# A change to a kernel

A Trainium2 kernel in raw Bass. Each change is traced through the code before it is run; then its result is given, and at the end why.

## The inputs

The reference program's inputs, by name, type and shape:

~~~text
x: float32 [12500, 32]
src: int32 [400000]
dst: int32 [400000]
edge_attr_32: float32 [400000, 32]
L0_gnn_w1_W: float32 [32, 32]
L0_gnn_w1_b: float32 [32]
L0_gnn_w2_W: float32 [32, 32]
L0_gnn_w2_b: float32 [32]
L0_gnn_a: float32 [1, 32]
L2_gnn_W1: float32 [96, 64]
L2_gnn_b1: float32 [64]
L2_gnn_W2: float32 [64, 32]
L2_gnn_b2: float32 [32]
~~~

## The kernel

This version passes the check below. Parts that the changes do not touch are left out, as marked.

~~~python
import concourse.bass as bass
from concourse import mybir
from contextlib import ExitStack
P = 128
N_NODES, N_EDGES, FEAT, HID = 12500, 400000, 32, 64
NH = -(-N_NODES // P)
N_PAD = NH * P
TILES = N_EDGES // P
SUB = 32
BLOCK = 512
N_BLOCKS = -(-(TILES + N_NODES - 1) // BLOCK)
SLOTS = N_BLOCKS * BLOCK
SLOT_COLS = SLOTS // P
PAIR = 2 * SUB
CHUNK = 512
LANES = CHUNK // P
GROUPS = 4
CHUNKS = -(-N_EDGES // CHUNK)
GROUP_CHUNKS = -(-CHUNKS // GROUPS)
GROUP_EDGES = GROUP_CHUNKS * CHUNK
E_PAD = GROUPS * GROUP_EDGES
ATTEND_STEPS, COUNT_SUBS = 4, 10
COUNTED_PAIRS = GROUP_CHUNKS // ATTEND_STEPS * COUNT_SUBS // 2
QUARTER = N_EDGES // GROUPS
STAGES = 3
GROUP = P
N_GROUPS = SLOTS // GROUP
GROUP_PAIRS = GROUP // PAIR
SPLIT_AT = 24
WINDOW = BLOCK // P
# ... lines 31 to 40 left out
READY = [min(N_BLOCKS, -(-(TILES + P * (h + 1)) // BLOCK)) for h in range(NH)]
# ... lines 42 to 45 left out
f32, bf16, i32, u8 = mybir.dt.float32, mybir.dt.bfloat16, mybir.dt.int32, mybir.dt.uint8
# ... lines 47 to 56 left out
def prepare_constants(nc, sb, sem, pb, D, S):
    zeros = sb("zeros", [P, NH * PAIR // 4], f32)
    ones_i = sb("ones_i", [P, 1], i32)
    theta = sb("theta", [P, 25], i32)
    theta_t = sb("theta_t", [P, 25], i32)
    tile_head_cols = -(-(TILES - 1) // P)
    src_pad = sb("src_pad", [P, LANES], i32)
    dst_run = TILES
    dst_sb = sb("dst_sb", [P, dst_run + 1], i32)
# ... lines 66 to 80 left out
    with nc.Block() as block:
        @block.sync
        def _(sp):
# ... lines 84 to 102 left out
            pad = (E_PAD - N_EDGES) // P
            sp.dma_start(D.keep[N_EDGES:E_PAD].rearrange("(p i) -> p i", p=P), zero_bf[:, 0:pad]).then_inc(flags_stored, 16)
            sp.dma_start(D.neg[N_EDGES:E_PAD].rearrange("(p i) -> p i", p=P), zero_bf[:, 0:pad]).then_inc(flags_stored, 16)
# ... lines 106 to 108 left out
        def _(act):
            act.wait_ge(zeroed, 1)
            act.dma_start(D.slot_flags[:].rearrange("(p i) o -> p (i o)", p=P),
                          zeros[:, 0:(SLOTS + P) // P].bitcast(i32)).then_inc(flags_zero, 16)
            for s in range(COUNTED_PAIRS, SLOTS // PAIR):
                act.dma_start(D.matrix[s], zeros[:].bitcast(u8)[:, 0:NH * PAIR]).then_inc(rest_zero, 16)
            act.wait_ge(rest_zero, 16 * (SLOTS // PAIR - COUNTED_PAIRS))
        @block.gpsimd
        def _(pool):
# ... lines 118 to 124 left out
            pg.iota(S.node_id[:], pattern=[[P, NH]], base=0, channel_multiplier=1,
# ... lines 126 to 134 left out
            pg.affine_select(out=S.before[:], in_=S.before[:], compare_op=ALU.is_gt, fill=0.0,
# ... lines 136 to 151 left out
        def _(dve):
            nc.vector.memset(zeros[:], 0.0)
            nc.vector.memset(zero_bf[:], 0.0).then_inc(zeroed, 1)
            nc.vector.memset(dst_sb[:, 0:1], -1).then_inc(zeroed, 1)
            nc.vector.memset(S.src_all, 0).then_inc(zeroed, 1)
            dve.wait_ge(dst_loaded, 32)
            nc.vector.tensor_tensor(keep[:], dst_sb[:, 1:dst_run + 1], dst_sb[:, 0:dst_run],
                                    ALU.is_equal).then_inc(keep_made, 1)
            dve.wait_ge(keep_made, 1)
            nc.vector.tensor_scalar(neg[:], keep[:], 1.0, -NEG, ALU.subtract, ALU.mult).then_inc(neg_made, 1)
            dve.wait_ge(made, 2)
            nc.vector.tensor_copy(S.ident_bf[:], S.ident[:])
def prepare_slots_and_nodes(nc, sb, sem, pb, D, S):
    C, B = SLOT_COLS, SLOT_BATCH
# ... lines 166 to 177 left out
    flags = sb("flags", [C, P], i32)
# ... lines 179 to 184 left out
    tile_idx = sb("tile_idx", [P, C], i32)
    edges = sb("edges", [P, 2, B, 2 * P], i32)
# ... lines 187 to 190 left out
    node_i = sb("node_i", [P, 2, C], i32)
    node_key = sb("node_key", [P, 2, C], bf16)
    per_node = sb("per_node", [P, 2, NH], f32)
    slot_row = sb("slot_row", [C, P], f32)
    node_row = sb("node_row", [C, P], u8)
    group_node = sb("group_node", [C, 1], f32)
# ... lines 197 to 202 stand in the diff
    p_node = pb("p_node", [P, 512], f32)
    p_w = p_a[0:FEAT, 384:384 + 3 * FEAT].rearrange("k (b f) -> k b f", f=FEAT)
    pad_zero = sem("nodes_pad_zeroed")
    x_loaded = sem("nodes_x_loaded")
    w_loaded = sem("nodes_w_loaded")
# ... lines 208 to 222 left out
    keys_turned = sem("slots_keys_turned")
    keys_kept = sem("slots_keys_kept")
    tallied = sem("slots_tally_step")
    tallies_made = sem("slots_tallies_made")
    tallies_added = sem("slots_tallies_added")
# ... lines 228 to 233 stand in the diff
        ins.then_inc(v, 1)
        nc.vector.wait_ge(v, steps[0])
        return steps[0]
    marks = {}
    def tally_tiles(batch):
# ... lines 239 to 244 left out
    with nc.Block() as block:
        @block.vector
        def _(dve):
# ... lines 248 to 252 left out
            nc.vector.tensor_scalar(a_neg[:], a_col[:].to_broadcast([FEAT, FEAT]), -1.0, None, ALU.mult).then_inc(a_made, 1)
# ... lines 254 to 260 left out
            link(nc.vector.tensor_tensor_scan(out=run[:], data0=ones[0:C], data1=flags_f[:], initial=0.0,
                                              op0=ALU.mult, op1=ALU.add))
# ... lines 263 to 265 left out
            link(nc.vector.tensor_tensor(slot_node[:], slot_row[:], whole[:], ALU.subtract))
            link(nc.vector.tensor_copy(group_node[:], slot_node[:, 0:1]))
            link(nc.vector.tensor_scalar(slot_node[:], slot_node[:], group_node[:], None, ALU.subtract))
            nc.vector.tensor_scalar(group_goes_on[:], flags_f[:, 0:1], COUNT_UNIT, None, ALU.mult)
            nc.vector.tensor_copy(node_row[:, 1:P], slot_node[:, 0:P - 1])
            marks["node_row"] = link(nc.vector.tensor_copy(node_row[:, 0:1], slot_node[:, P - 1:P]))
            marks["node_two"] = link(nc.vector.tensor_copy(node_two[:].rearrange("c t w -> c w t"),
# ... lines 273 to 276 left out
            link(nc.vector.tensor_tensor(node_of[:], S.slot_id[:], tile_of[:], ALU.subtract))
            marks["tile_idx"] = link(nc.vector.tensor_copy(tile_idx[:], tile_of[:]))
            link(nc.vector.tensor_copy(node_i[:, 0], node_of[:]))
            link(nc.vector.tensor_scalar(node_i[:, 1], node_i[:, 0], 7, None, ALU.logical_shift_right))
            link(nc.vector.tensor_scalar(node_i[:, 1], node_i[:, 1], 1, None, ALU.add))
            link(nc.vector.tensor_scalar(node_i[:, 0], node_i[:, 0], 127, None, ALU.bitwise_and))
            link(nc.vector.tensor_copy(node_key[:, 0], node_i[:, 1]))
            link(nc.vector.tensor_copy(node_key[:, 1], node_i[:, 0]))
            base = steps[0]
            for batch in range(N_BATCHES):
# ... lines 287 to 295 left out
                nc.vector.tensor_scalar(dst, src, 7, None, ALU.logical_shift_right).then_inc(v, 1)
                nc.vector.tensor_reduce(count[:, at], match, AX.X, ALU.add).then_inc(tallied, 1)
                dve.wait_ge(v, batch * 4 + (base + 2))
                nc.vector.scalar_tensor_tensor(key_hi[:], dst, 1.0, match, ALU.add, ALU.mult).then_inc(v, 1)
                nc.vector.tensor_scalar(src, src, 127, None, ALU.bitwise_and).then_inc(v, 1)
# ... lines 301 to 310 left out
                nc.vector.tensor_tensor(slot_hi[:, :, 1], slot_hi[:, :, 0],
                                        count[:, at].unsqueeze(2).to_broadcast([P, B, NH]), ALU.mult).then_inc(tallies_made, 1)
            steps[0] = base + 4 * N_BATCHES
            dve.wait_ge(tallies_added, N_BATCHES)
            marks["per_node"] = link(nc.vector.tensor_copy(per_node[:].rearrange("p w h -> p (w h)"), p_node[:, 0:2 * NH]))
            dve.wait_ge(summed, 2)
            before = p_a[:, 0:2 * NH].rearrange("p (w h) -> p w h", w=2)
            of_column = p_a[:, 2 * NH:4 * NH].rearrange("p (w h) -> p w h", w=2)
            for w in range(2):
                last = link(nc.vector.tensor_tensor_scan(out=S.stat[:, w], data0=ones[:, 0:NH], data1=of_column[:, w], initial=0.0,
                                                         op0=ALU.mult, op1=ALU.add))
            link(nc.vector.tensor_tensor(S.stat[:], S.stat[:], of_column, ALU.subtract))
# ... lines 323 to 328 stand in the diff
                pe.wait_ge(emptied, i * 4)
                pe.wait_ge(x_staged, i + 1)
                for j in range(STEP):
                    last = nc.tensor.transpose(p_x[0:FEAT].rearrange("f b e -> f (b e)")[:, j * P:(j + 1) * P], x_step[:, j, :], S.ident[:])
                last.then_inc(x_turned, 1)
# ... lines 334 to 347 left out
            pe.wait_ge(v, marks["node_two"])
# ... lines 349 to 375 left out
            pe.wait_ge(v, marks["per_node"])
# ... lines 377 to 381 left out
        def _(act):
# ... lines 383 to 397 left out
            def list_first_sources():
                src_of = S.src_all[:, 0:E_PAD // P].rearrange("p (g c j) -> p g c j", g=GROUPS, j=LANES)
# ... lines 400 to 406 left out
            for i in range(N_BATCHES):
# ... lines 408 to 414 left out
                for n, key in enumerate((S.key_hi, S.key_lo)):
                    act.wait_ge(keys_turned, 2 * i + n + 1)
                    nc.scalar.copy(key[:, i * B * P:(i + 1) * B * P],
                                   p_keys[:].rearrange("p b e -> p (b e)")[:, 0:B * P]).then_inc(keys_kept, 1)
                if not is_last:
# ... lines 420 to 425 stand in the diff
            sp.dma_start(w_nat[:, 1, :], D.w1_W[:, :]).then_inc(w_loaded, 16)
            sp.dma_start(a_col[:], D.a[:, :].rearrange("o k -> k o"), allow_slow_non_contiguous=True).then_inc(w_loaded, 16)
            sp.dma_start(w_all[FEAT:FEAT + 1, 0, :], D.w2_b[:].unsqueeze(0)).then_inc(w_loaded, 16)
            sp.dma_start(w_all[FEAT:FEAT + 1, 2, :], D.w1_b[:].unsqueeze(0)).then_inc(w_loaded, 16)
            slot_rows = D.slot_flags[:].rearrange("v o -> (v o)")
# ... lines 431 to 434 left out
            sp.wait_ge(v, marks["node_row"])
# ... lines 436 to 450 left out
        def _(pool):
            nc.gpsimd.iota(slot_row[:], pattern=[[1, P]], base=0, channel_multiplier=P,
                           allow_small_or_imprecise_dtypes=True).then_inc(row_made, 1)
            pool.wait_ge(v, marks["tile_idx"])
            for c in range(C):
                batch = c // B
                if batch >= 2 and c % B == 0:
                    pool.wait_ge(keys_made, batch - 1)
                nc.gpsimd.indirect_dma_start(out=edges[:, batch % 2, c % B, :], out_offset=None, in_=D.edge_table[:, :],
                                             in_offset=rows_of(tile_idx[:, c:c + 1])).then_inc(gathered[batch % 2], 16)
            pool.wait_ge(keys_made, N_BATCHES)
            pool.wait_ge(S.first_listed, 2)
            pool.wait_ge(table_stored, 16 * NODE_STEPS)
            for g in range(GROUPS):
# ... lines 465 to 515 stand in the diff
    HALF = LANES // 2
    ring, rows = S.ring, S.rows
    pack = sb("pack", [P, 2, LANES, 2, GROUPS, FEAT], f32)
    neg = sb("neg0", [P, 2, CHUNK], bf16)
    peak = sb("peak", [P, 2, CHUNK + 1], f32)
    args = sb("args", [P, 2, 2, CHUNK], f32)
# ... lines 522 to 531 left out
    stage = sb("stage", [P, STAGES, NH, PAIR], u8)
    p_val = pb("p_val", [P, CHUNK], f32)
    p_score = pb("p_score", [P, CHUNK], f32)
    p_back = pb("p_back", [P, CHUNK], f32)
    p_num = p_back[:, 0:HALF * P].rearrange("p (j f) -> p j f", f=P)
    p_stat = p_back[:, HALF * P:HALF * P + 2 * LANES * GROUPS].rearrange("p (w j g) -> p w j g", w=2, g=GROUPS)
    p_decay = pb("p_decay", [P, CHUNK], f32)
    counts = pb("counts", [P, 2, 2, 512], f32)
# ... lines 540 to 563 left out
    SHARE = [range(t * COUNT_SUBS // ATTEND_STEPS, (t + 1) * COUNT_SUBS // ATTEND_STEPS) for t in range(ATTEND_STEPS)]
# ... lines 565 to 578 left out
    with nc.Block() as block:
        @block.gpsimd
        def _(pool):
            def gather(i, t):
                _, u, n = step_of(i, t)
                before = n if isinstance(n, int) else pool.snap(pool.to_reg(n))
                pool.wait_ge(S.first_listed, 2)
                pool.wait_ge(packed[u], before)
                pool.wait_ge(listed[u], before)
                for g in range(GROUPS):
                    for j in range(LANES):
                        nc.gpsimd.indirect_dma_start(out=rows[:, u, g, j, :], out_offset=None, in_=D.table0[:, :],
                                                     in_offset=rows_of(ring[:, u, g, j:j + 1])).then_inc(gathered[u], 16)
            for t in range(1, ATTEND_STEPS):
                gather(0, t)
            with pool.Fori(1, TURNS) as i:
                for t in range(ATTEND_STEPS):
                    gather(i, t)
        @block.tensor
        def _(pe):
# ... lines 599 to 632 left out
            def one(i, t, is_last):
                for m in SHARE[t]:
# ... lines 635 to 642 left out
        def _(dve):
# ... lines 644 to 648 left out
            def compare(i, m):
                s, u, n = sub_of(i, m)
                dve.wait_ge(paired, s * 2 + 2)
                dve.wait_ge(counted[u], n * QUARTERS)
                for hots, ramp, two, width in ((hot_hi, S.ramp_hi, key2_hi, NH), (hot_lo, S.ramp_lo, key2_lo, P)):
                    for first in range(0, SUB, PIECE):
                        piece = slice(first, first + PIECE)
                        last = nc.vector.tensor_tensor(
                            hots[:, u, piece].rearrange("p v (h t) -> p v h t", t=2),
                            ramp[:].rearrange("p (h t) -> p h t", t=2).unsqueeze(1).to_broadcast([P, PIECE, width // 2, 2]),
                            two[:, u, piece].unsqueeze(2).to_broadcast([P, PIECE, width // 2, 2]), ALU.is_equal)
                    last.then_inc(hot, 1)
            def scan_scores(i, t):
                c, u, n = step_of(i, t)
                dve.wait_ge(v, c * V)
                dve.wait_ge(back[u], n)
                dve.wait_ge(flagged[u], n * 16 + 16)
                dve.wait_ge(turned[u], n + 1)
                nc.vector.tensor_tensor_scan(out=peak[:, u, 1:], data0=neg[:, u], data1=p_score[:],
                                             initial=peak[:, u, 0:1], op0=ALU.add, op1=ALU.max).then_inc(v, 1)
                dve.wait_ge(v, c * V + 1)
                nc.vector.tensor_tensor(args[:, u, 0], peak[:, u, 0:CHUNK], neg[:, u], ALU.add).then_inc(v, 1)
                nc.vector.tensor_tensor(args[:, u, 1], p_score[:], peak[:, u, 1:], ALU.subtract)
                dve.wait_ge(v, c * V + 2)
                nc.vector.tensor_tensor(args[:, u, 0], args[:, u, 0], peak[:, u, 1:], ALU.subtract).then_inc(exponents, 1)
                nc.vector.tensor_copy(peak[:, 1 - u, 0:1], peak[:, u, CHUNK:]).then_inc(v, 1)
            def scan_sums(i, t):
                c, u, n = step_of(i, t)
                dve.wait_ge(scanned, c * 2)
                dve.wait_ge(weighed, c + 1)
                nc.vector.tensor_tensor(value[:], weight[:, u], p_val[:], ALU.mult).then_inc(used[u], 1)
                nc.vector.tensor_tensor_scan(out=den[:, u], data0=p_decay[:], data1=weight[:, u],
                                             initial=den[:, 1 - u, CHUNK - 1:], op0=ALU.mult, op1=ALU.add).then_inc(scanned, 1)
                dve.wait_ge(used[u], n + 1)
# ... lines 683 to 692 stand in the diff
        def _(act):
            src_after = S.src_all[:, 2 * LANES:2 * LANES + E_PAD // P].rearrange("p (g c j) -> p g c j", g=GROUPS, j=LANES)
            def pair_keys(first, u):
                for two, key in ((key2_hi, S.key_hi), (key2_lo, S.key_lo)):
                    nc.scalar.copy(two[:, u], key[:, bass.ds(first, SUB)].unsqueeze(2).to_broadcast([P, SUB, 2])).then_inc(paired, 1)
# ... lines 698 to 712 left out
            def keep_counts(i, m):
                s, u, n = sub_of(i, m)
                act.wait_ge(hot, s * 2)
                pair_keys(s * SUB + SUB, 1 - u)
                w = m // 2 % STAGES
                act.wait_ge(pair_stored[w], (i * pairs_on[w] + m // 2 // STAGES) * 16)
                for r in range(QUARTERS):
                    act.wait_ge(counted[u], n * QUARTERS + (r + 1))
                    at = u * SUB + r * SLOTS_Q
                    nc.scalar.copy(stage[:, w, :, at:at + SLOTS_Q].rearrange("p h (b v) -> p h b v", b=2),
                                   counts[:, r % 2, :, 0:4 * NH].rearrange("p b (v h) -> p h b v", h=NH)).then_inc(staged[r % 2], 1)
            def weigh(i, t):
                c, u, n = step_of(i, t)
                act.wait_ge(exponents, c + 1)
                act.wait_ge(scanned, c * 2)
                nc.scalar.activation(p_decay[:], args[:, u, 0], ACT.Exp)
                nc.scalar.activation(weight[:, u], args[:, u, 1], ACT.Exp).then_inc(weighed, 1)
            def put_out(i, t):
# ... lines 731 to 733 left out
                nc.scalar.copy(out[:, u, :, 0:HALF, 0:FEAT],
                               p_num.rearrange("p j (g f) -> p g j f", g=GROUPS)).then_inc(half_emptied, 1)
                nc.scalar.copy(out[:, u, :, :, FEAT:Y0_ROW],
                               p_stat.rearrange("p w j g -> p g j w")).then_inc(half_emptied, 1)
                act.wait_ge(back[u], n + 1)
# ... lines 739 to 747 stand in the diff
                keep_counts(i, SHARE[t][-1])
                put_out(i, t)
            load_flags(0, 0)
            pack_rows(0, 0)
            pair_keys(0, 0)
            over_steps(act, one)
        @block.sync
        def _(sp):
            sp.wait_ge(begun, 1)
            with sp.Fori(0, TURNS) as i:
# ... lines 758 to 761 left out
                for t in range(ATTEND_STEPS):
                    for m in SHARE[t]:
                        if m % 2:
# ... lines 765 to 767 left out
                            sp.dma_start(D.matrix[bass.ds(i * PAIRS + m // 2, 1), :, :].rearrange("s p x -> p (s x)"),
                                         stage[:, w].rearrange("p h v -> p (h v)")).then_inc(pair_stored[w], 16)
# ... lines 770 to 779 left out
def normalize(dve, link, T, S, out, cols, nth):
    T, square, mean, spread = T[:, cols], S.square[:, cols], S.stat[:, 0, cols], S.stat[:, 1, cols]
    link(dve.tensor_reduce(mean, T, AX.X, ALU.add))
    link(dve.tensor_scalar(mean, mean, 1.0 / FEAT, None, ALU.mult))
    link(dve.tensor_tensor(T, T, over_features(mean), ALU.subtract))
    link(dve.tensor_tensor(square, T, T, ALU.mult))
    link(dve.tensor_reduce(spread, square, AX.X, ALU.add))
    dve.tensor_scalar(spread, spread, 1.0 / FEAT, EPS, ALU.mult, ALU.add).then_inc(S.root_go, 1)
    dve.wait_ge(S.root_done, nth)
    link(dve.reciprocal(mean, spread))
    return link(dve.tensor_tensor(out[:, cols], T, over_features(mean), ALU.mult))
def take_root(nc, act, S, cols, nth):
    act.wait_ge(S.root_go, nth)
    nc.scalar.activation(S.stat[:, 1, cols], S.stat[:, 1, cols], ACT.Sqrt).then_inc(S.root_done, 1)
def finish_attention(nc, sb, sem, pb, D, S):
    S.square = sb("square_finish_attention", [P, NH, FEAT], f32)
    last = sb("last", [P, NH, Y0_ROW], f32)
    cut = sb("cut", [P, GROUPS - 1, Y0_ROW], f32)
    cut_dst = sb("cut_dst", [P, GROUPS - 1, 2], i32)
    cut_dst_f = sb("cut_dst_f", [P, GROUPS - 1, 2], f32)
    top = sb("top", [P, NH], f32)
# ... lines 801 to 809 left out
    steps, sided = [0], []
    def link(ins):
        steps[0] += 1
        ins.then_inc(v, 1)
        nc.vector.wait_ge(v, steps[0])
        return steps[0]
    with nc.Block() as block:
        @block.sync
        def _(sp):
            for g in range(GROUPS - 1):
                e = (g + 1) * GROUP_EDGES - 1
                sp.dma_start(cut[:, g, :], D.scan0[e:e + 1, :].to_broadcast([P, Y0_ROW])).then_inc(cuts, 16)
                sp.dma_start(cut_dst[:, g, :], D.dst[e:e + 2].unsqueeze(0).to_broadcast([P, 2])).then_inc(cuts, 16)
        @block.gpsimd
        def _(pool):
            for h in range(NH):
                nc.gpsimd.indirect_dma_start(out=last[:, h, :], out_offset=None, in_=D.scan0[:, :],
                                             in_offset=rows_of(S.last_edge[:, h:h + 1])).then_inc(gathered[h // SLICE], 16)
        @block.vector
        def _(dve):
            dve.wait_ge(cuts, 32 * (GROUPS - 1))
            link(nc.vector.tensor_copy(cut_dst_f[:], cut_dst[:]))
            for g in range(GROUPS - 1):
                link(nc.vector.tensor_scalar(other[:], S.node_id[:], cut_dst_f[:, g, 0:1], None, ALU.is_equal))
                link(nc.vector.scalar_tensor_tensor(other[:], S.node_id[:], cut_dst_f[:, g, 1:2], other[:], ALU.is_equal, ALU.mult))
                link(nc.vector.tensor_scalar(other[:], other[:], 1.0, -NEG, ALU.subtract, ALU.mult))
# ... lines 836 to 840 left out
            for n, cols in enumerate(STRETCHES):
# ... lines 842 to 847 left out
                sided.append(link(nc.vector.tensor_tensor(side[:, :, cols], side[:, :, cols],
                                                          top[:, cols].unsqueeze(1).to_broadcast([P, GROUPS, many]), ALU.subtract)))
                dve.wait_ge(weighed, n + 1)
                own, sums, whole = side[:, GROUPS - 1, cols], S.work[:, cols], total[:, cols]
                link(nc.vector.tensor_tensor(whole, ends[:, :, FEAT], own, ALU.mult))
                link(nc.vector.tensor_tensor(sums, ends[:, :, 0:FEAT], over_features(own), ALU.mult))
                for g in range(GROUPS - 1):
                    link(nc.vector.scalar_tensor_tensor(whole, side[:, g, cols], cut[:, g, FEAT:FEAT + 1], whole, ALU.mult, ALU.add))
                    link(nc.vector.tensor_tensor(part[:, cols], over_features(side[:, g, cols]),
                                                 cut[:, g, 0:FEAT].unsqueeze(1).to_broadcast([P, many, FEAT]), ALU.mult))
                    link(nc.vector.tensor_tensor(sums, sums, part[:, cols], ALU.add))
                link(nc.vector.reciprocal(one, whole))
                link(nc.vector.tensor_tensor(one, one, S.has_edges[:, cols], ALU.mult))
                link(nc.vector.tensor_tensor(sums, sums, over_features(one), ALU.mult))
# ... lines 862 to 864 left out
        def _(act):
            for n, cols in enumerate(STRETCHES):
                act.wait_ge(v, sided[n])
                nc.scalar.activation(side[:, :, cols], side[:, :, cols], ACT.Exp).then_inc(weighed, 1)
                take_root(nc, act, S, cols, n + 1)
def propagate(nc, sb, sem, pb, D, S, name, turn, before, after):
    ROUNDS = 3
    raw = sb("raw", [P, RAW_BUFFERS, GROUP_PAIRS, NH * PAIR], u8)
    part = sb("part", [P, 2, NH, 2, GROUP // 2], u16)
# ... lines 874 to 876 left out
    mask = sb("mask", [P, 2, GROUP], f32)
    added = sb("added", [P, 2, FEAT], f32)
    whole = sb("whole", [P, LANES, FEAT], f32)
    p_dense = pb("p_dense", [P, RAW_BUFFERS, 512], f32)
    p_whole = pb("p_whole", [P, RAW_BUFFERS, 512], f32)
# ... lines 882 to 889 left out
    begin, end = READY[0], N_BLOCKS
    columns = {j: slice(READY.index(j), READY.index(j) + READY.count(j)) for j in range(begin, end + 1)}
    offset = columns[begin + 1].start - (begin + 1) * WINDOW
    assert all(columns[j] == slice(j * WINDOW + offset, j * WINDOW + offset + WINDOW) for j in range(begin + 1, end))
    early = columns[end - 1].start
# ... lines 895 to 912 left out
    def root_of(j):
        return j + (first_root + 1 - begin)
    def normalized_until(j):
        return j + (turn * many + 1 - begin)
    def raw_ready(eng, k, b, u, q):
        _, uses, pairs = place_of(k, b, u)
# ... lines 919 to 929 left out
    def widen_on_dve(k, b, u):
# ... lines 931 to 934 left out
        nc.vector.tensor_scalar(bits[:, :, :, 0], pairs_of, 255, None, ALU.bitwise_and)
        nc.vector.tensor_scalar(bits[:, :, :, 1], pairs_of, 8, None, ALU.logical_shift_right).then_inc(widened[1][u], 1)
    with nc.Block() as block:
        @block.sync
        def _(sp):
            with sp.Fori(first, first + ROUNDS) as k:
                with sp.Fori(0, N_BLOCKS) as b:
                    for u in range(LANES):
                        uses = sp.snap(sp.to_reg(k * N_BLOCKS + b))
                        sp.wait_ge(S.tables_done, 1)
                        for q in range(len(SIDES)):
                            sp.wait_ge(widened[q][u], uses)
                        sp.dma_start(raw[:, u], D.matrix[bass.ds(b * (LANES * GROUP_PAIRS) + u * GROUP_PAIRS, GROUP_PAIRS), :, :]
                                     .rearrange("s p x -> p s x")).then_inc(loaded[u], 16)
        @block.scalar
        def _(act):
            def keep_sums(k, b, u):
# ... lines 952 to 956 left out
                if u == LANES - 1:
                    act.wait_ge(kept, n + 1)
                    act.dma_start(D.slot_sums[bass.ds(b * BLOCK, BLOCK), :].rearrange("(p j) f -> p (j f)", j=LANES),
                                  whole[:].rearrange("p j f -> p (j f)")).then_inc(stored, 16)
            def root(j):
                act.wait_ge(S.root_go, root_of(j))
                spread_of = S.stat[:, 1, columns_of(j)]
                nc.scalar.activation(spread_of, spread_of, ACT.Sqrt).then_inc(S.root_done, 1)
# ... lines 965 to 996 left out
            with act.Fori(1, begin + 2) as b:
                of_block(k, b)
            of_block(k, begin + 2, done=begin)
            with act.Fori(begin + 3, N_BLOCKS - 1) as b:
# ... lines 1001 to 1003 left out
            for j in (end - 2, end - 1, end):
# ... lines 1005 to 1009 left out
        def _(pe):
            def spread_sums(k, b, u):
                n, uses, _ = place_of(k, b, u)
                pe.wait_ge(S.tables_done, 1)
# ... lines 1014 to 1065 left out
        def _(dve):
            steps = [0]
            def stepping(count):
                done = [0]
                def step(ins):
                    done[0] += 1
                    ins.then_inc(v, 1)
                    dve.wait_ge(v, count + done[0])
                return step
            def counted(many_steps):
                step = stepping(steps[0])
                steps[0] += many_steps
                return step
            def take_high(k, cols, step):
                x, parts = S.x[:, cols], split_of(k)[:, cols]
                if before is not None:
                    step(nc.vector.tensor_tensor(x, x, over_features(before[:, cols]), ALU.mult))
                step(nc.vector.tensor_copy(parts[:, :, 0, :], x))
            def take_middle(k, cols, step):
                x, parts = S.x[:, cols], split_of(k)[:, cols]
                step(nc.vector.tensor_tensor(x, x, parts[:, :, 0, :], ALU.subtract))
                step(nc.vector.tensor_copy(parts[:, :, 1, :], x))
            def take_low(k, cols, step):
                x, parts = S.x[:, cols], split_of(k)[:, cols]
                step(nc.vector.tensor_tensor(x, x, parts[:, :, 1, :], ALU.subtract))
# ... lines 1091 to 1096 left out
            def take(k, j, step):
# ... lines 1098 to 1100 left out
                step(nc.vector.tensor_tensor(x, x, over_features(after[:, cols]), ALU.mult))
                step(nc.vector.scalar_tensor_tensor(work, x, 0.25, work, ALU.mult, ALU.add))
# ... lines 1103 to 1105 left out
            def average(j, step):
                work, mean = S.work[:, columns_of(j)], S.stat[:, 0, columns_of(j)]
                step(nc.vector.tensor_reduce(mean, work, AX.X, ALU.add))
                step(nc.vector.tensor_scalar(mean, mean, 1.0 / FEAT, None, ALU.mult))
            def center(j, step):
                work, mean = S.work[:, columns_of(j)], S.stat[:, 0, columns_of(j)]
                step(nc.vector.tensor_tensor(work, work, over_features(mean), ALU.subtract))
                step(nc.vector.tensor_tensor(square[:, 0:width_of(j)], work, work, ALU.mult))
            def vary(j, step):
                variance = S.stat[:, 1, columns_of(j)]
                step(nc.vector.tensor_reduce(variance, square[:, 0:width_of(j)], AX.X, ALU.add))
                nc.vector.tensor_scalar(variance, variance, 1.0 / FEAT, EPS, ALU.mult, ALU.add).then_inc(S.root_go, 1)
# ... lines 1118 to 1122 left out
            def finish(j, step):
                cols = columns_of(j)
                mean, variance = S.stat[:, 0, cols], S.stat[:, 1, cols]
                dve.wait_ge(S.root_done, root_of(j))
                step(nc.vector.reciprocal(mean, variance))
                nc.vector.tensor_tensor(S.x[:, cols], S.work[:, cols], over_features(mean), ALU.mult).then_inc(normalized, 1)
            def add_group(k, b, u):
# ... lines 1130 to 1133 left out
                nc.vector.tensor_scalar(mask[:, u % 2], rows[:, numbers], S.node_col[:, column], 1.0 / COUNT_UNIT, ALU.is_equal, ALU.mult)
# ... lines 1135 to 1139 left out
                nc.vector.scalar_tensor_tensor(added[0:1, u % 2], whole[0:1, (u - 1) % LANES], goes_on[:, column],
                                               added[0:1, u % 2], ALU.mult, ALU.add).then_inc(carried[u], 1)
# ... lines 1142 to 1144 left out
            def until_first_sums(k):
# ... lines 1146 to 1151 left out
                with dve.Fori(1, begin + 1) as b:
                    for u in range(LANES):
                        one(k, b, u)
            def round_of(k):
# ... lines 1156 to 1166 left out
                block(begin + 1, counted(each))
                with dve.Fori(begin + 2, N_BLOCKS) as b:
                    block(b, stepping(b * each + (steps[0] - (begin + 2) * each)))
                steps[0] += (N_BLOCKS - 2 - begin) * each
                widen_on_dve(k + 1, 0, 1)
                for j in (end - 1, end):
                    take_and_split(k, j, counted(each))
            def last_round(k):
                def block(b, step):
# ... lines 1176 to 1178 left out
                    if not (isinstance(b, int) and b == begin + 1):
# ... lines 1180 to 1190 left out
                block(begin + 1, counted(TAKE + CENTER))
                block(begin + 2, counted(each))
                with dve.Fori(begin + 3, N_BLOCKS - 1) as b:
                    block(b, stepping(b * each + (steps[0] - (begin + 3) * each)))
                steps[0] += (N_BLOCKS - 4 - begin) * each
                block(N_BLOCKS - 1, counted(each))
                finish(end - 2, counted(FINISH))
                take_and_center(k, end - 1, counted(TAKE + CENTER))
                finish(end - 1, counted(FINISH))
                take_and_center(k, end, counted(TAKE + CENTER))
                finish(end, counted(FINISH))
            start = counted(2 + 2 * SPLIT)
            start(nc.vector.memset(whole[:], 0.0))
            start(nc.vector.tensor_scalar(S.work[:], S.x[:], 1.25, None, ALU.mult))
# ... lines 1205 to 1212 left out
        def _(pool):
            def spread_rows(j):
                pool.wait_ge(normalized, normalized_until(j))
                for h in range(columns[j].start, columns[j].stop):
                    nc.gpsimd.indirect_dma_start(out=D.inject[:, :], out_offset=rows_of(S.first_edge[:, h:h + 1]),
                                                 in_=S.x[:, h, :], in_offset=None).then_inc(S.rows_placed, 16)
            for k in range(first, first + ROUNDS):
                spreads = turn == 0 and k == first + ROUNDS - 1
                for j in range(begin, end + 1):
                    if j > begin:
                        pool.wait_ge(gathered, gathers_until(k, j - 1))
                    pool.wait_ge(stored, (k * N_BLOCKS + j) * 16)
                    for h in range(columns[j].start, columns[j].stop):
                        nc.gpsimd.indirect_dma_start(out=S.x[:, h, :], out_offset=None, in_=D.slot_sums[0:j * BLOCK, :],
                                                     in_offset=rows_of(S.last_slot[:, h:h + 1])).then_inc(gathered, 16)
                    if spreads and j > begin + 1:
                        spread_rows(j - 2)
                if spreads:
                    for j in (end - 1, end):
                        spread_rows(j)
def judge_edges(nc, sb, sem, pb, D, S):
# ... lines 1234 to 1238 left out
    ring = sb("ring2", [P, RING, ROWS], i32)
# ... lines 1240 to 1253 left out
    p_hid = pb("p_hid", [P, 2, HALVES, CHUNK], f32)
    p_msg = pb("p_msg", [P, 2, CHUNK], f32)
    firsts = pb("p_firsts", [P, CHUNK], f32)
    cut_dst = sb("cut_dst", [P, GROUPS], i32)
# ... lines 1258 to 1303 left out
    with nc.Block() as block:
        @block.gpsimd
        def _(pool):
            def gather(it, u):
                freed = awaited(pool, it * RING + (u - RING + 1))
                listings = awaited(pool, it * RING + (u + 1 - RING))
                pool.wait_ge(begun, 1)
                await_count(pool, src_turned, freed)
                await_count(pool, listed, listings)
                for lane in range(ROWS):
                    nc.gpsimd.indirect_dma_start(out=src_rows[:, u, lane, :], out_offset=None, in_=D.table2[:, :],
                                                 in_offset=rows_of(ring[:, u, lane:lane + 1])).then_inc(gathered[u], 16)
            pool.wait_ge(S.group_sems[-1], 16 * WINDOWS)
            pool.wait_ge(first_listed, 16 * GROUPS)
            pool.wait_ge(cuts_loaded, 16 * (GROUPS - 1))
            for q in range(1, GROUPS):
                nc.gpsimd.indirect_dma_start(out=cut_x[:, q, :], out_offset=None, in_=D.table2[:, :],
                                             in_offset=rows_of(cut_dst[:, q:q + 1])).then_inc(cuts_gathered, 16)
            over_steps(pool, gather)
# ... lines 1323 to 1398 left out
        def _(dve):
# ... lines 1400 to 1404 left out
            def front(it, u):
# ... lines 1406 to 1413 left out
                nc.vector.tensor_tensor_scan(out=dst_feat[:, u % 2], data0=keep[:, u], data1=firsts[:],
                                             initial=dst_feat[:, 1 - u % 2, CHUNK - 1:],
                                             op0=ALU.mult, op1=ALU.add).then_inc(held, 1)
# ... lines 1417 to 1481 left out
def finish_judging(nc, sb, sem, pb, D, S):
    S.square = sb("square_finish_judging", [P, NH, FEAT], f32)
# ... lines 1484 to 1490 left out
    cut_dst = sb("cut_dst2", [P, CUTS, 2], i32)
# ... lines 1492 to 1498 left out
    steps = [0]
    def link(ins):
        steps[0] += 1
        ins.then_inc(v, 1)
        nc.vector.wait_ge(v, steps[0])
        return steps[0]
    with nc.Block() as block:
        @block.sync
        def _(sp):
            sp.dma_start(b2[:], D.b2[:].unsqueeze(0).to_broadcast([P, FEAT])).then_inc(b2_loaded, 16)
            for c in range(CUTS):
                e = (c + 1) * QUARTER - 1
                sp.dma_start(cut[:, c], D.scan2[e:e + 1, :].to_broadcast([P, FEAT])).then_inc(cut_loaded, 16)
                sp.dma_start(cut_dst[:, c], D.dst[e:e + 2].unsqueeze(0).to_broadcast([P, 2])).then_inc(cut_loaded, 16)
        @block.gpsimd
        def _(pool):
            for h in range(NH):
                nc.gpsimd.indirect_dma_start(out=best[:, h, :], out_offset=None, in_=D.scan2[:, :],
                                             in_offset=rows_of(S.last_edge[:, h:h + 1])).then_inc(gathered[h // SLICE], 16)
        @block.vector
        def _(dve):
            link(nc.vector.tensor_scalar(none[:], S.has_edges[:], 1.0, -2.0 * NEG, ALU.subtract, ALU.mult))
            dve.wait_ge(cut_loaded, 32 * CUTS)
            link(nc.vector.tensor_copy(cut_dst_f[:], cut_dst[:]))
            for c in range(CUTS):
                for side in range(2):
                    link(nc.vector.tensor_scalar(both[:, side], S.node_id[:], cut_dst_f[:, c, side:side + 1], None, ALU.is_equal))
                link(nc.vector.tensor_tensor(both[:, 0], both[:, 0], both[:, 1], ALU.mult))
                link(nc.vector.tensor_scalar(both[:, 0], both[:, 0], 1.0, -NEG, ALU.subtract, ALU.mult))
                reach = part if c == 0 else more
                link(nc.vector.tensor_tensor(reach[:], cut[:, c].unsqueeze(1).to_broadcast([P, NH, FEAT]), over_features(both[:, 0]), ALU.add))
                if c:
                    link(nc.vector.tensor_tensor(part[:], part[:], more[:], ALU.max))
            dve.wait_ge(b2_loaded, 16)
            for n, cols in enumerate(SLICES):
                top = best[:, cols]
                dve.wait_ge(gathered[n], 2 * 16 * SLICE)
                link(nc.vector.tensor_tensor(top, top, part[:, cols], ALU.max))
                link(nc.vector.tensor_tensor(top, top, b2[:].unsqueeze(1).to_broadcast([P, SLICE, FEAT]), ALU.add))
                link(nc.vector.tensor_tensor(top, top, over_features(none[:, cols]), ALU.add))
                link(nc.vector.tensor_tensor(top, top, S.x[:, cols], ALU.max))
                link(nc.vector.tensor_tensor(S.work[:, cols], top, S.x[:, cols], ALU.add))
                normalize(nc.vector, link, S.work, S, S.x, cols, root + n + 1)
        @block.scalar
        def _(act):
            for n, cols in enumerate(SLICES):
                take_root(nc, act, S, cols, root + n + 1)
def graph_layers(nc, x, src, dst, attr, w1_W, w1_b, w2_W, w2_b, a, W1, b1, W2, b2, out, upto=99, only=None):
    D = Names()
    D.x, D.src, D.dst, D.attr, D.out = x, src, dst, attr, out
    D.w1_W, D.w1_b, D.w2_W, D.w2_b, D.a = w1_W, w1_b, w2_W, w2_b, a
    D.W1, D.b1, D.W2, D.b2 = W1, b1, W2, b2
    def dram(name, shape, dt):
        return nc.dram_tensor(name, shape, dt, kind="Internal").ap()
    D.slot_flags = dram("slot_flags", [SLOTS + P, 1], i32)
    D.edge_table = dram("edge_table", [TILES, 2 * P], i32)
    D.keep = dram("keep_flags", [E_PAD], bf16)
    D.neg = dram("neg_flags", [E_PAD], bf16)
    D.inject = dram("inject", [E_PAD + N_PAD, FEAT], f32)
    D.table0 = dram("table0", [N_PAD, 2 * FEAT], f32)
    D.table2 = dram("table2", [N_PAD, FEAT], f32)
    D.matrix = dram("matrix", [SLOTS // PAIR, P, NH * PAIR], u8)
    D.node_rows = dram("node_rows", [SLOT_COLS, P], u8)
    D.goes_on = dram("groups_go_on", [SLOT_COLS, 1], f32)
    D.scan0 = dram("scan0", [E_PAD, Y0_ROW], f32)
    D.scan2 = dram("scan2", [N_EDGES, FEAT], f32)
    D.slot_sums = dram("slot_sums", [SLOTS, FEAT], f32)
    with ExitStack() as whole:
        def keeper(stack, alloc, prefix=""):
            return lambda name, *spec: stack.enter_context(alloc(prefix + name, *spec))
        sb = keeper(whole, nc.sbuf_tensor)
        sem = keeper(whole, nc.semaphore)
        S = Names()
        S.tables_done = sem("tables_done")
        S.root_go, S.root_done = sem("variance_made"), sem("root_taken")
        S.slice_gathered = [sem(f"ends_of_slice{n}_gathered") for n in range(len(SLICES))]
        S.rows_loaded = sem("propagate_rows_loaded")
        S.raw_loaded, S.group_carried = (
            [sem(f"propagate_{what}{u}") for u in range(RAW_BUFFERS)] for what in ("raw_loaded", "group_carried"))
        S.part_widened, S.part_multiplied = (
            [[sem(f"propagate_part{q}_{what}{u}") for u in range(many)] for q in range(len(SIDES))]
            for what, many in (("widened", RAW_BUFFERS), ("multiplied", 2)))
        S.group_sems = [sem("propagate_" + what) for what in (
            "x_split", "parts_summed", "groups_spread", "groups_kept", "block_stored", "sums_gathered", "columns_normalized", "columns_put_out")]
        S.rows_placed = sem("spread_rows_placed")
        S.x = sb("x_sb", [P, NH, FEAT], f32)
        S.spare = sb("spare", [P, NH * FEAT + E_PAD // P + 2 * LANES], f32)
        S.base = S.spare[:, 0:NH * FEAT].rearrange("p (h f) -> p h f", f=FEAT)
        S.src_all = S.spare[:, NH * FEAT:].bitcast(i32)
        S.stat = sb("stat", [P, 2, NH], f32)
        S.ident = sb("ident", [P, P], f32)
        S.ident_bf = sb("ident_bf", [P, P], bf16)
        S.before = sb("before", [P, P], f32)
        S.group_pick = sb("group_pick", [P, GROUPS], f32)
        S.ramp_hi = sb("ramp_hi", [P, NH], bf16)
        S.ramp_lo = sb("ramp_lo", [P, P], bf16)
        S.slot_id = sb("slot_id", [P, SLOT_COLS], f32)
        S.node_col = sb("node_col", [P, SLOT_COLS], f32)
        S.node_id = sb("node_id", [P, NH], f32)
        S.has_edges, S.mean_scale, S.norm_scale = (
            sb(name, [P, NH], f32) for name in ("has_edges", "mean_scale", "norm_scale"))
        S.last_slot, S.last_edge, S.first_edge = (
            sb(name, [P, NH], i32) for name in ("last_slot", "last_edge", "first_edge"))
        def stage(build, *more):
            if only and build.__name__ not in only:
                return
            with ExitStack() as local:
                prefix = "_".join([build.__name__, *more[:1], ""])
                build(nc, keeper(local, nc.sbuf_tensor, prefix), sem, keeper(local, nc.psum_tensor, prefix), D, S, *more)
        stages = [lambda: stage(prepare_constants)]
        def matrix():
            with ExitStack() as local:
                S.key_hi = keeper(local, nc.sbuf_tensor)("key_hi_all", [P, SLOTS + SUB], bf16)
                S.key_lo = keeper(local, nc.sbuf_tensor)("key_lo_all", [P, SLOTS + SUB], bf16)
                S.ring = keeper(local, nc.sbuf_tensor)("ring", [P, 2, GROUPS, LANES], i32)
                S.rows = keeper(local, nc.sbuf_tensor)("rows", [P, 2, GROUPS, LANES, 2 * FEAT], f32)
# ... lines 1615 to 1621 stand in the diff
                   lambda: stage(propagate, "mean", 0, None, S.mean_scale),
                   lambda: stage(judge_edges), lambda: stage(finish_judging),
                   lambda: stage(propagate, "norm", 1, S.norm_scale, S.norm_scale)]
        for run in stages[:upto]:
            run()
# ... lines 1627 to 1643 left out
~~~

## The check

Each version is built for the chip and then run in the instruction-level simulator with its race detector on. The run must end, and the outputs must be finite and agree with the reference within bounds. A version can fail by a data race, a semaphore race, a deadlock, NaN or inf, wrong values, a read of memory that it has not written, or a refusal by the build. The simulator fills memory that was never written with NaN and refuses most reads of bytes that still belong to an earlier tile.

## Change 1, to the kernel above

~~~diff
--- before.py
+++ after.py
@@ -197,6 +197,10 @@
     group_goes_on = sb("group_goes_on", [C, 1], f32)
     slot_node = sb("slot_node", [C, P], f32)
     node_two = sb("node_two", [C, 2, P // 2], f32)
+    own, place = tile_idx[:, 0:NH], node_i[:, :, 0:NH]
+    end, begin = S.stat[:, 1], S.mean_scale[:]
+    deg = sb("deg", [P, NH], f32)
+    tmp = sb("tmp", [P, NH], f32)
     p_a = pb("p_a", [P, 512], f32)
     p_keys = pb("p_keys", [P, 4, 1024], bf16)
     p_x = pb("p_x", [P, 2, 512], f32)
@@ -228,6 +232,7 @@
     src_loaded = sem("slots_src_index_loaded")
     row_made = sem("slots_first_row_made")
     row_stored = sem("slots_first_row_stored")
+    rooted = sem("ends_root_taken")
     steps = [0]
     def link(ins):
         steps[0] += 1
@@ -323,6 +328,29 @@
             link(nc.vector.tensor_tensor(S.stat[:], S.stat[:], before, ALU.add))
             link(nc.vector.tensor_copy(S.mean_scale[:], S.stat[:, 1]))
             link(nc.vector.tensor_tensor(S.stat[:], S.stat[:], per_node[:], ALU.add))
+            link(nc.vector.tensor_scalar(S.stat[:, 0], S.stat[:, 0], -1.0, None, ALU.add))
+            link(nc.vector.tensor_copy(own, S.stat[:, 0]))
+            link(nc.vector.tensor_scalar(place[:, 0], own, BLOCK - 1, None, ALU.bitwise_and))
+            link(nc.vector.tensor_tensor(S.last_slot[:], own, place[:, 0], ALU.subtract))
+            link(nc.vector.tensor_scalar(place[:, 1], place[:, 0], 7, None, ALU.logical_shift_right))
+            link(nc.vector.tensor_scalar(place[:, 0], place[:, 0], 1, None, ALU.add))
+            link(nc.vector.tensor_scalar(place[:, 0], place[:, 0], GROUP - 1, 2, ALU.bitwise_and, ALU.logical_shift_left))
+            link(nc.vector.tensor_tensor(place[:, 0], place[:, 0], place[:, 1], ALU.add))
+            link(nc.vector.tensor_tensor(S.last_slot[:], S.last_slot[:], place[:, 0], ALU.add))
+            link(nc.vector.tensor_tensor(deg[:], end, begin, ALU.subtract))
+            link(nc.vector.tensor_scalar(S.has_edges[:], deg[:], 0.0, None, ALU.is_gt))
+            link(nc.vector.tensor_scalar(tmp[:], end, -1.0, 0.0, ALU.add, ALU.max))
+            link(nc.vector.tensor_copy(S.last_edge[:], tmp[:]))
+            link(nc.vector.tensor_scalar(tmp[:], S.node_id[:], float(E_PAD), None, ALU.add))
+            link(nc.vector.tensor_tensor(begin, begin, tmp[:], ALU.subtract))
+            link(nc.vector.tensor_tensor(begin, begin, S.has_edges[:], ALU.mult))
+            link(nc.vector.tensor_tensor(begin, begin, tmp[:], ALU.add))
+            link(nc.vector.tensor_copy(S.first_edge[:], begin))
+            marks["degree"] = link(nc.vector.tensor_scalar(tmp[:], deg[:], 1.0, None, ALU.max))
+            link(nc.vector.reciprocal(S.mean_scale[:], tmp[:]))
+            dve.wait_ge(rooted, 1)
+            link(nc.vector.reciprocal(deg[:], end))
+            nc.vector.tensor_tensor(S.norm_scale[:], deg[:], S.has_edges[:], ALU.mult).then_inc(S.tables_done, 1)
         @block.tensor
         def _(pe):
             def node_step(i):
@@ -420,6 +448,8 @@
                     for n in range(BESIDE):
                         node_step(i * BESIDE + (AT_FIRST + n))
             act.wait_ge(table_stored, 16 * NODE_STEPS)
+            act.wait_ge(v, marks["degree"])
+            nc.scalar.activation(end, tmp[:], ACT.Sqrt).then_inc(rooted, 1)
         @block.sync
         def _(sp):
             sp.dma_start(w_nat[:, 0, :], D.w2_W[:, :]).then_inc(w_loaded, 16)
@@ -465,51 +495,6 @@
                 for j in range(LANES):
                     nc.gpsimd.indirect_dma_start(out=S.rows[:, 0, g, j, :], out_offset=None, in_=D.table0[:, :],
                                                  in_offset=rows_of(S.ring[:, 0, g, j:j + 1])).then_inc(S.rows_gathered[0], 16)
-def prepare_ends(nc, sb, sem, pb, D, S):
-    own = sb("own", [P, NH], i32)
-    end, begin = S.stat[:, 1], S.mean_scale[:]
-    deg = sb("deg", [P, NH], f32)
-    tmp = sb("tmp", [P, NH], f32)
-    place = sb("place", [P, 2, NH], i32)
-    v = sem("ends_vector_step")
-    rooted = sem("ends_root_taken")
-    steps = [0]
-    def link(ins):
-        steps[0] += 1
-        ins.then_inc(v, 1)
-        nc.vector.wait_ge(v, steps[0])
-        return steps[0]
-    with nc.Block() as block:
-        @block.vector
-        def _(dve):
-            link(nc.vector.tensor_scalar(S.stat[:, 0], S.stat[:, 0], -1.0, None, ALU.add))
-            link(nc.vector.tensor_copy(own[:], S.stat[:, 0]))
-            link(nc.vector.tensor_scalar(place[:, 0], own[:], BLOCK - 1, None, ALU.bitwise_and))
-            link(nc.vector.tensor_tensor(S.last_slot[:], own[:], place[:, 0], ALU.subtract))
-            link(nc.vector.tensor_scalar(place[:, 1], place[:, 0], 7, None, ALU.logical_shift_right))
-            link(nc.vector.tensor_scalar(place[:, 0], place[:, 0], 1, None, ALU.add))
-            link(nc.vector.tensor_scalar(place[:, 0], place[:, 0], GROUP - 1, 2, ALU.bitwise_and, ALU.logical_shift_left))
-            link(nc.vector.tensor_tensor(place[:, 0], place[:, 0], place[:, 1], ALU.add))
-            link(nc.vector.tensor_tensor(S.last_slot[:], S.last_slot[:], place[:, 0], ALU.add))
-            link(nc.vector.tensor_tensor(deg[:], end, begin, ALU.subtract))
-            link(nc.vector.tensor_scalar(S.has_edges[:], deg[:], 0.0, None, ALU.is_gt))
-            link(nc.vector.tensor_scalar(tmp[:], end, -1.0, 0.0, ALU.add, ALU.max))
-            link(nc.vector.tensor_copy(S.last_edge[:], tmp[:]))
-            link(nc.vector.tensor_scalar(tmp[:], S.node_id[:], float(E_PAD), None, ALU.add))
-            link(nc.vector.tensor_tensor(begin, begin, tmp[:], ALU.subtract))
-            link(nc.vector.tensor_tensor(begin, begin, S.has_edges[:], ALU.mult))
-            link(nc.vector.tensor_tensor(begin, begin, tmp[:], ALU.add))
-            link(nc.vector.tensor_copy(S.first_edge[:], begin))
-            ready = link(nc.vector.tensor_scalar(tmp[:], deg[:], 1.0, None, ALU.max))
-            link(nc.vector.reciprocal(S.mean_scale[:], tmp[:]))
-            dve.wait_ge(rooted, 1)
-            link(nc.vector.reciprocal(deg[:], end))
-            nc.vector.tensor_tensor(S.norm_scale[:], deg[:], S.has_edges[:], ALU.mult).then_inc(S.tables_done, 1)
-            S.root_at = ready
-        @block.scalar
-        def _(act):
-            act.wait_ge(v, S.root_at)
-            nc.scalar.activation(end, tmp[:], ACT.Sqrt).then_inc(rooted, 1)
 def attend_and_count(nc, sb, sem, pb, D, S):
     EACH = GROUPS * LANES
     QUARTERS, SLOTS_Q = 4, SUB // 4
@@ -683,10 +668,10 @@
                 nc.vector.tensor_tensor_scan(out=num[:, u], data0=p_decay[:], data1=value[:],
                                              initial=num[:, 1 - u, CHUNK - 1:], op0=ALU.mult, op1=ALU.add).then_inc(scanned, 1)
             def one(i, t, is_last):
-                for m in SHARE[t][:-1]:
+                compare(i, SHARE[t][0])
+                scan_scores(i, t)
+                for m in SHARE[t][1:]:
                     compare(i, m)
-                scan_scores(i, t)
-                compare(i, SHARE[t][-1])
                 scan_sums(i, t)
             over_steps(dve, one)
         @block.scalar
@@ -739,9 +724,10 @@
                 nc.scalar.copy(out[:, u, :, HALF:LANES, 0:FEAT],
                                p_num.rearrange("p j (g f) -> p g j f", g=GROUPS)).then_inc(emptied, 1)
             def one(i, t, is_last):
-                for m in SHARE[t][:-1]:
+                keep_counts(i, SHARE[t][0])
+                weigh(i, t)
+                for m in SHARE[t][1:-1]:
                     keep_counts(i, m)
-                weigh(i, t)
                 if not is_last:
                     load_flags(*after(i, t))
                     pack_rows(*after(i, t))
@@ -1615,7 +1601,6 @@
                 S.first_listed = sem("attend_first_sources_listed")
                 S.rows_gathered = [sem(f"attend_rows{u}_gathered") for u in range(2)]
                 stage(prepare_slots_and_nodes)
-                stage(prepare_ends)
                 stage(attend_and_count)
             S.work = sb("work", [P, NH, FEAT], f32)
         stages += [matrix, lambda: stage(finish_attention),
~~~

### Trace

1. Diff in order.
 - Hunk 1: `own` becomes a view of `tile_idx[:, 0:NH]`, and `place` a view of `node_i[:, :, 0:NH]`. `deg` and `tmp` are new `[P, NH]` f32 buffers, and `end` and `begin` alias `S.stat[:, 1]` and `S.mean_scale[:]`.
 - Hunk 2: semaphore `rooted`.
 - Hunk 3: the ends chain joins the DVE stream of `prepare_slots_and_nodes`, on its `v` and `steps`.
 - Hunk 4: the Sqrt joins the end of that stage's ACT stream.
 - Hunk 5: `prepare_ends` goes, with its own `v`, `own`, `place` and `S.root_at`.
 - Hunk 6: in `attend_and_count`, DVE runs `scan_scores` after the first compare of a share.
 - Hunk 7: ACT runs `weigh` after the first `keep_counts`.
 - Hunk 8: the stage call goes.

2. Shapes. NH = ceil(12500/128) = 98. TILES = 3125, so TILES + N_NODES - 1 = 15624, which gives 31 blocks, 15872 slots and C = SLOT_COLS = 124. A 98-column view fits in 124. `tile_idx` and `node_i` are i32, the dtype of the old `own` and `place`, so the bitwise operations and the shifts keep the operand types they had. `place[:, 0]` is `[P, 98]`, as before. Growth is 2 × 392 = 784 bytes per partition. Buffers of this stage are left out, so no total can be formed, and the growth is small.

3. Does writing `own` destroy gather offsets still in use? Pool reads `tile_idx[:, c:c + 1]` for c from 0 to 123 in indirect DMAs that increment `gathered[batch % 2]`. The new write `tensor_copy(own, S.stat[:, 0])` comes after `dve.wait_ge(tallies_added, N_BATCHES)`. The tallies are made from `edges`, the destination of those gathers. The Trainium skill's DMA page says that only the full completion count means the data has landed, and a finished gather has used its offsets. The DVE line that waits on `gathered` is among lines 287 to 295, left out. The printed code shows a tally for every batch, each needing its gathered edges, so the last tally stands behind the last gather.

4. Does writing `place` disturb `node_i`? The printed reads of `node_i` are DVE operations ending in `link(nc.vector.tensor_copy(node_key[:, 1], node_i[:, 0]))`. `link` makes DVE wait for its own completion, so both copies into `node_key` are finished long before the ends chain. No printed line gives `node_i` to another engine.

5. Do the counts of `v` still name one step each? The batch loop adds four per batch, and `steps[0] = base + 4 * N_BATCHES` accounts for them. Each later link adds one and waits at once. `marks["degree"]` is the value returned after `tensor_scalar(tmp[:], deg[:], 1.0, None, ALU.max)`. The vector function stands before the scalar function in the Block, as with `marks["node_two"]`, so the key exists when ACT's wait is built. All printed increments of `v` are on DVE, and ACT's wait cannot be met by a different step.

6. The root handshake. ACT: `act.wait_ge(v, marks["degree"])`, then `activation(end, tmp[:], ACT.Sqrt)` incrementing `rooted`. Earlier DVE uses of `end` are `deg = end - begin` and `tmp = max(end - 1, 0)`, both linked below the mark. After the mark DVE only reads `tmp` into `S.mean_scale`, a read beside ACT's read. It touches `end` again after `dve.wait_ge(rooted, 1)`. The overwritten `deg` was last read by the linked step that produced `tmp`. All operands are SBUF.
 `begin` is `S.mean_scale`, written by the linked copy of `S.stat[:, 1]`. The last use of `begin`, into `S.first_edge`, is linked before the reciprocal overwrites it.

7. Could the handshake hang? ACT reaches its wait after its `table_stored` wait. Nothing printed that feeds that count depends on the appended DVE instructions. DVE needs ACT in the appended chain only after `degree`, and Pool waits on `v` for `marks["tile_idx"]`, a count reached before the appended chain, and on `keys_made`, `first_listed` and `table_stored`, none of these three incremented by the appended chain. `S.tables_done` still rises once, and waits on it ask for 1. No printed wait remains on `S.root_at` or on the removed `v`.

8. The attend shares. t × 10 // 4 gives 0, 2, 5, 7, 10, so the shares are {0,1}, {2,3,4}, {5,6}, {7,8,9}. For two members, `[:-1]` and `[0]` are the same member and `[1:-1]` is empty, so order does not change at t = 0 and 2. At t = 1 DVE goes from c2 c3 scan c4 sums to c2 scan c3 c4 sums. ACT goes from k2 k3 weigh load pack k4 to k2 weigh k3 load pack k4. Each member is still counted exactly once.

9. Is there a DVE and ACT cycle at t = 1? c3 waits for `paired` from `pair_keys` in k2, which precedes weigh and needs only `hot` of c2. weigh waits for `exponents` from scan, which stands before c3. k3 waits for `hot` of c3, which needs nothing after weigh. c4 waits for `paired` from k3. `scan_sums` waits for `weighed`, already issued before k3. At t = 3 the same holds with 7, 8, 9, and the next turn's compare of 0 waits for k9, before `put_out`. The printed waits close in a line, not a loop.

10. PE is the remaining party. `scan_scores` waits for `turned[u]` at n + 1. If PE turned step t only after counting member 3, that count would need `hot` of c3, now behind the scan, and DVE and PE would stall. PE's body after `for m in SHARE[t]:` is lines 635 to 642, left out, so the place of the turn is not printed.
 What is visible: `pack_rows(*after(i, t))` runs one step ahead, before the last `keep_counts` of step t. The single `p_val` must be consumed by `scan_sums(t)` before the next turn writes it. A turn at the end of step t, or at the first member of t + 1, satisfies the new order. A turn tied to a middle member of its own share fails, and nothing printed points to one. This is the open risk.

11. Memory reuse under the earlier weigh. `p_decay` is one bank, read by `scan_sums` of the previous step, and `act.wait_ge(scanned, c * 2)` covers both of its scans. For c = 1 that is 2, reached only after both finished. `weight[:, u]` was last read two steps back, which that count also covers. `args[:, u]` is written by the earlier scan. Its last ACT reader was weigh of c - 2, whose `weighed` count `scan_sums(c - 2)` awaited on DVE before this scan. `peak` and `args` keep their waits `v` at c × V, + 1, + 2. DVE writes `peak[:, 1 - u, 0:1]` in the same sequence as before, because compare touches only `hot_hi` and `hot_lo`.

12. Compare and count buffers. The order of compares among themselves and of `keep_counts` among themselves is unchanged, so `hot`, `paired`, `counted`, `staged` and `pair_stored` reach the same values. The counts for members 3 and 8 now reach ACT after weigh. Sync issues their stores later in the same step.

13. Weighing. The riskiest new access is the write of `own` over the gather offsets, closed by `dve.wait_ge(tallies_added, N_BATCHES)`. The handshake is closed by `rooted` and `marks["degree"]`. The one suspicion left is a stall through the unseen PE order at t = 1 or t = 3, which no printed line supports. The forecast is a pass, with a hang as the second possibility.

Verdict before the run: it passes the check (chance of passing: 80 in 100).

### Result

The version passed the check. It also gave the right result on a Trainium2 chip.

## Why change 1 passed

A near version was refused by the build:

~~~text
AssertionError: ran out of SBUF while allocating tensor prepare_slots_and_nodes_place (dt.int32[128, 2, 98]); need 784B, have 408B (base=228936, top=229344)
  line 1604, in matrix: stage(prepare_slots_and_nodes)
  line 1594, in stage: build(nc, keeper(local, nc.sbuf_tensor, prefix), sem, keeper(local, nc.psum_tensor, prefix), D, S, *more)
  line 204, in prepare_slots_and_nodes: place = sb("place", [P, 2, NH], i32)
  line 1555, in <lambda>: return lambda name, *spec: stack.enter_context(alloc(prefix + name, *spec))
~~~

From that version to this one:

~~~diff
--- before.py
+++ after.py
@@ -198,9 +198,8 @@
     slot_node = sb("slot_node", [C, P], f32)
     node_two = sb("node_two", [C, 2, P // 2], f32)
-    own = sb("own", [P, NH], i32)
+    own, place = tile_idx[:, 0:NH], node_i[:, :, 0:NH]
     end, begin = S.stat[:, 1], S.mean_scale[:]
     deg = sb("deg", [P, NH], f32)
     tmp = sb("tmp", [P, NH], f32)
-    place = sb("place", [P, 2, NH], i32)
     p_a = pb("p_a", [P, 512], f32)
     p_keys = pb("p_keys", [P, 4, 1024], bf16)
@@ -331,7 +330,7 @@
             link(nc.vector.tensor_tensor(S.stat[:], S.stat[:], per_node[:], ALU.add))
             link(nc.vector.tensor_scalar(S.stat[:, 0], S.stat[:, 0], -1.0, None, ALU.add))
-            link(nc.vector.tensor_copy(own[:], S.stat[:, 0]))
-            link(nc.vector.tensor_scalar(place[:, 0], own[:], BLOCK - 1, None, ALU.bitwise_and))
-            link(nc.vector.tensor_tensor(S.last_slot[:], own[:], place[:, 0], ALU.subtract))
+            link(nc.vector.tensor_copy(own, S.stat[:, 0]))
+            link(nc.vector.tensor_scalar(place[:, 0], own, BLOCK - 1, None, ALU.bitwise_and))
+            link(nc.vector.tensor_tensor(S.last_slot[:], own, place[:, 0], ALU.subtract))
             link(nc.vector.tensor_scalar(place[:, 1], place[:, 0], 7, None, ALU.logical_shift_right))
             link(nc.vector.tensor_scalar(place[:, 0], place[:, 0], 1, None, ALU.add))
~~~

The tight place is SBUF space. `prepare_ends` had its own local scope, so its buffers were freed and not stacked on those of `prepare_slots_and_nodes`. Merged, they must stand beside `edges`, `flags` and the rest.

The near version allocated `own` (392 bytes), `deg` and `tmp` (392 each), then `place`. The message says 784 bytes needed, 408 left: 376 short.

The line `own, place = tile_idx[:, 0:NH], node_i[:, :, 0:NH]` removes both allocations. Without `own` the base would be about 400 bytes lower, so about 800 bytes remain below the top where `place` failed. The rule (no allocation past the top) comes from the message.

The aliases bring a second risk: overwriting live data. `dve.wait_ge(tallies_added, N_BATCHES)` puts the write of `own` after the last tally, hence after the gathers that used `tile_idx` as offsets; the wait on `gathered` itself is left out. The printed DVE uses of `node_i` end with the linked copies into `node_key`. The types agree (i32) and 98 columns fit in 124.

The reordered scan and `weigh` keep their waits; the place of the PE turn is not printed.

The trace in hindsight. The forecast was right. Step 3 decided the reuse of `tile_idx`, and step 4 that of `node_i`. Step 9 misreads one wait: each compare adds 2 to `hot`, so `act.wait_ge(hot, s * 2)` makes k2 wait for c1 and k3 for c2, where the step names c2 and c3. Its finding of no cycle between DVE and ACT stands, because the true waits ask for earlier compares. 

Step 2 recounts correctly (98 columns, 124 slot columns, 784 bytes), but "the growth is small" hid the tightest limit: the message implies about 800 bytes left after that growth, and `place` at 784 plus `own` at 392 would not have fit. The trace therefore never said why the views were needed.

Step 3 rested in part on the left-out `gathered` wait, and step 10 on the left-out PE body. The passing run settles the stall feared in step 10 for the simulator, and the correct run on the chip agrees.

To carry over. When a stage with its own buffer scope is merged into another, count its buffers on top of the host stage's. Where views of old buffers replace them, check that every earlier reader, the offsets of indirect DMAs included, is finished before the first new write.
